# A change to a kernel

A Trainium2 kernel in raw Bass. Each change is traced through the code before it is run; then its result is given, and at the end why.

## The inputs

The reference program's inputs, by name, type and shape:

~~~text
x: float32 [6250, 128]
src: int32 [106250]
dst: int32 [106250]
edge_attr_64: float32 [106250, 64]
edge_weight: float32 [106250]
L0_gnn_We1: float32 [64, 128]
L0_gnn_be1: float32 [128]
L0_gnn_We2: float32 [128, 128]
L0_gnn_be2: float32 [128]
L0_gnn_Wt: float32 [1, 128]
L0_gnn_bt: float32 [128]
L0_gnn_Wn1: float32 [256, 128]
L0_gnn_bn1: float32 [128]
L0_gnn_Wn2: float32 [128, 128]
L0_gnn_bn2: float32 [128]
~~~

## The kernel

This version passes the check below. Parts that the changes do not touch are left out, as marked.

~~~python
from contextlib import ExitStack
import concourse.bass as bass
from concourse import mybir
ALU = mybir.AluOpType
ACT = mybir.ActivationFunctionType
AX_X = mybir.AxisListType.X
F32 = mybir.dt.float32
BF16 = mybir.dt.bfloat16
I32 = mybir.dt.int32
DVE_ENGINE = mybir.EngineType.DVE
PE_ENGINE = mybir.EngineType.PE
ACT_ENGINE = mybir.EngineType.Activation
P = 128
TILES = 4
GE = TILES * P
SG = 4
SE = SG * GE
W = 64
EPS = 1e-5
NEWTON = 3
NEWTON_START = 0x5f375a86
RSTD_STEPS = 3 + 3 * NEWTON
BT = 4
XCH = 2
RING = 4
PAIR = 2
PE2 = PAIR * GE
EF_LAG, MSG_LAG, H_LAG, SUM_LAG, ADD_LAG, SUPER_LAG = 1, 2, 3, 3, 4, 6
RAW, RAW_BEFORE = 8, 4
ORDER = [0, 2, 1, 3]
SRC_AT = 7
def gnn_kernel(nc, x, src, dst, edge_attr, edge_weight, We1, be1, We2, be2, Wt, bt, Wn1, bn1, Wn2, bn2, out):
    N, C = x.shape
    E, F = edge_attr.shape
    SUPERS = 1 + E // SE
    G = SUPERS * SG
    SHARED = SUPERS * SE - E
    PAIRS = G // PAIR
    BODY = 4
    SLOTS = PAIR * BODY
    TURNS = SUPERS // 2
    SPAN_TABLES = 4
    SUFFIX_STEPS = next(n for n in range(16) if 1 << n >= SUPERS)
    STEPS = PAIRS + SUPER_LAG - 1
    ROWS = [P, G - P]
    BN = BT * P
    FULL = N // BN
    LAST = N - FULL * BN
    BLOCKS = [(P, BT)] * FULL + [(LAST, 1)]
    CHUNKS = FULL // XCH
    JOBS = BLOCKS + [(P, BT)] * RAW_BEFORE
    ZERO = -(-(N + W) // len(BLOCKS))
    assert C == P and F == 64 and E % SE and SUPERS % 2 == 0 and P < G <= 2 * P
    assert FULL % XCH == 0 and 0 < LAST <= P and 0 < SHARED <= GE
    assert TILES * C == BT * C and BT * C == BN and RAW == 2 * SG == SLOTS and RAW_BEFORE == SG
    table = nc.dram_tensor("node_table", (N, C), F32).ap()
    spans_dram = nc.dram_tensor("spans_dram", (G, 2), I32).ap()
    with ExitStack() as ctx:
        def sb(name, shape, dt=F32):
            return ctx.enter_context(nc.sbuf_tensor(name, shape, dt))
        def psum(name, shape):
            return ctx.enter_context(nc.psum_tensor(name, shape, F32))
        def sem(name):
            return ctx.enter_context(nc.semaphore(name))
# ... lines 65 to 74 left out
        staged_own = sb("staged_own", [P, 3, BT * C])
        raw_own = sb("raw_own", [P, RAW - RAW_BEFORE, GE])
        acc = sb("acc", [P, 2, N + W])
        sums, counts = acc[:, 0, :], acc[:, 1, :]
# ... lines 79 to 83 left out
        src_e = sb("src_e", [P, G, TILES], I32)
        raw_e = sb("raw_e", [P, RAW, TILES], I32)
        dst_e = sb("dst_e", [P, G, TILES])
        dst_more = sb("dst_more", [P, TILES])
# ... lines 88 to 108 left out
        raw_rows = ([h[:, SLOTS - RAW_BEFORE + g, :] for g in range(RAW_BEFORE)]
                    + [raw_own[:, g, :] for g in range(RAW - RAW_BEFORE)])
        raw_pairs = [h[:, 4:6, :], h[:, 6:8, :], raw_own[:, 0:2, :], raw_own[:, 2:4, :]]
        xT = efw[:, :, :].rearrange("p a (b t n) -> p (a b) t n", b=2, t=BT)
# ... lines 113 to 116 left out
        psS = psum("psS", [P, 512])
        psE = psum("psE", [P, 2, GE])
        psM = psum("psM", [P, PAIR, GE])
        pair_sums = psS[:, 0:PAIR * W].rearrange("p (q w) -> p q w", q=PAIR)
        y_ps = psS[:, PAIR * W:PAIR * W + 2 * C]
        last_sums = [psS[:, 0:W], psT[:, 0:W]]
        xT_banks = [psT[:, :], psS[:, :]]
        table_banks = [psE[:, 0, :], psE[:, 1, :], psM[:, 0, :], psM[:, 1, :]]
        end_banks = [psM[:, 0, 0:C], psE[:, 1, 0:C], psH[:, 0, 0:C], psH[:, 1, 0:C]]
        ids_banks = [[psH[:, 0, :], psH[:, 1, :]], [psM[:, 0, :], psM[:, 1, :]]]
        raw_bank = psS[:, :]
        raw_xT = onehot[:, 1, :, :].rearrange("p t w -> p (t w)")
        wn1_in, weights_in, late_in, src_in, dst_in = (
            sem(n) for n in ("wn1_in", "weights_in", "late_in", "src_in", "dst_in"))
        x_in = [sem(f"x_in{i}") for i in range(CHUNKS + 1)]
        table_out = [sem(f"table_out{i}") for i in range(3)]
        span_out, spans_in = sem("span_out"), sem("spans_in")
        ea_in = [sem(f"ea_in{i}") for i in range(2)]
        ew_in = [sem(f"ew_in{i}") for i in range(2)]
        raw_e_in = [sem(f"raw_e_in{i}") for i in range(3)]
        raw_in = [sem(f"raw_in{i}") for i in range(RAW)]
        gather_in = [sem(f"gather_in{i}") for i in range(BODY)]
        last_gather_in = [sem(f"last_gather_in{i}") for i in range(1 + TILES)]
        y_out = sem("y_out")
        ident_ready, zero_ready, window_ids_ready, tables_zero = (
            sem(n) for n in ("ident_ready", "zero_ready", "window_ids_ready", "tables_zero"))
        xT_ps, xT_ready, table_ps, table_ready = (sem(n) for n in ("xT_ps", "xT_ready", "table_ps", "table_ready"))
        raw_xT_ps, raw_xT_ready, raw_ps, raw_ready = (
            sem(n) for n in ("raw_xT_ps", "raw_xT_ready", "raw_ps", "raw_ready"))
        src_cast, dst_cast, dst_moved = sem("src_cast"), sem("dst_cast"), sem("dst_moved")
        dst_shifted = sem("dst_shifted")
        src_ps, dst_ps, src_e_ready, dst_e_ready = (
            sem(n) for n in ("src_ps", "dst_ps", "src_e_ready", "dst_e_ready"))
        span_found, span_ready, spans_ready = (sem(n) for n in ("span_found", "span_ready", "spans_ready"))
        eaT_ps, eaT_ready, h1_ps, h1_ready, tw_ready = (
            sem(n) for n in ("eaT_ps", "eaT_ready", "h1_ps", "h1_ready", "tw_ready"))
        ef_ps, efw_ready, msg_ps, pre_ready, h_ready = (
            sem(n) for n in ("ef_ps", "efw_ready", "msg_ps", "pre_ready", "h_ready"))
        onehot_ready, hits_ready, last_counted = (sem(n) for n in ("onehot_ready", "hits_ready", "last_counted"))
        sum_ps, sums_ready, acc_added, y_copied = (
            sem(n) for n in ("sum_ps", "sums_ready", "acc_added", "y_copied"))
        last_pre, last_h = sem("last_pre"), sem("last_h")
        more_first, more_onehot, more_moved, more_hits, more_counted, more_sum, more_added = (
            sem(n) for n in ("more_first", "more_onehot", "more_moved", "more_hits", "more_counted", "more_sum",
                             "more_added"))
        staged, lowest_step, mean_var_ready = sem("staged"), sem("lowest_step"), sem("mean_var_ready")
        end_ps, end_y = sem("end_ps"), sem("end_y")
        mean_var = sb("mean_var", [P, BT + 1, 2])
        var, half, rstd, shift = (sb(n, [P, BT + 1]) for n in ("var", "half", "rstd", "shift"))
        bits = sb("bits", [P, BT + 1], I32)
        class Room:
            def __init__(self, name, rows, n, at, free, bank, sums, counts, y, x_at):
                self.rows, self.bank, self.sums, self.counts, self.y, self.x_at = rows, bank, sums, counts, y, x_at
                self.at = at
                self.stats = sb(f"{name}_stats", [rows, n, 6])
                self.y_ps, self.y_ready, self.stats_ready, self.moments_ready = (
                    sem(f"{name}_{what}") for what in ("y_ps", "y_ready", "stats_ready", "moments_ready"))
                self.rstd_step, self.shift_ready, self.y_done = (
                    sem(f"{name}_{what}") for what in ("rstd_step", "shift_ready", "y_done"))
                self.free = free
        def tiled(a):
            return a.rearrange("p (t c) -> p t c", c=C)
# ... lines 179 to 184 left out
        def by_block(a):
            return a[0:FULL * BN].rearrange("(b p t) c -> p b (t c)", p=P, t=BT), a[FULL * BN:N]
# ... lines 187 to 189 left out
        def wait(eng, semaphore, value):
            if not (isinstance(value, int) and value <= 0):
                eng.wait_ge(semaphore, value)
        def wait_table(eng):
            for r, n in enumerate((RING, RING, len(BLOCKS) - 2 * RING)):
                eng.wait_ge(table_out[r], 16 * n)
        def live(i, k, lag):
            return not isinstance(i, int) or 0 <= i * BODY + k - lag < PAIRS
        def upto(n):
            return min(n, PAIRS) if isinstance(n, int) else n
        def super_at(i, k):
            return i * 2 + (k - SUPER_LAG) // 2
        def super_live(i, k):
            return k % 2 == 0 and (not isinstance(i, int) or 0 <= super_at(i, k) < SUPERS)
        def super_place(k):
            return (k - SUPER_LAG) * PAIR % SLOTS
        checked = {}
        def straight_line(eng, step, finish):
            for s in range(STEPS):
                if s == BODY:
                    eng.wait_ge(spans_ready, SPAN_TABLES)
                    eng.nop(nofuse=True)
                step(s // BODY, s % BODY)
                finish(s // BODY, s % BODY)
        def main_loop(eng, engine, step, finish, end, held):
# ... lines 215 to 218 left out
            eng.wait_ge(spans_ready, SPAN_TABLES)
            eng.nop(nofuse=True)
            most = nc.values_load(widest_all[0:1, 0:1], engines=(engine,), min_val=0, max_val=N - 1)
            with eng.If(most < W):
# ... lines 223 to 245 left out
        STAGE, TILE, Y, SCALE, ROWS_AT = 0, 1, 3, 0, 1
        def count_blocks(eng, name):
            blocks = eng.alloc_register(name)
            eng.reg_mov(blocks, 0)
            return blocks
        def lowest_of(engine, i):
            return nc.values_load(lowest[0:1, bass.ds(i * 2 - 2, 1)], engines=(engine,), min_val=0, max_val=N - 1)
        def finish_one(eng, blocks, low, work, last):
            b = eng.snap(blocks, min_val=0, max_val=FULL)
            with eng.If(low - b * BN >= BN):
                work(eng.snap(blocks, min_val=0, max_val=FULL - 1))
                if last:
                    eng.reg_add(blocks, blocks, 1)
        def widest_of(engine, m):
            return nc.values_load(widest[0:1, bass.ds(m, 1)], engines=(engine,), min_val=0, max_val=N - 1)
        def span_of(engine, g):
            return (nc.values_load(spans[0:1, bass.ds(g, 1), 0], engines=(engine,), min_val=0, max_val=N - 1),
                    nc.values_load(spans[0:1, bass.ds(g, 1), 1], engines=(engine,), min_val=0, max_val=N - 1))
        def least_of(engine, g):
            return nc.values_load_multi_w_load_instructions(
                spans[0:1, bass.ds(g, PAIR), 0], engines=(engine,), min_val=0, max_val=N - 1,
                skip_runtime_bounds_check_because="the least of the group's nodes, which the inputs bound")[1]
        def by_group(a):
            return [a[E - SE:E].rearrange("(g e) -> g e", e=GE),
                    a[0:(P - SG) * GE].rearrange("(g e) -> g e", e=GE),
                    a[(P - SG) * GE:(G - SG) * GE].rearrange("(g e) -> g e", e=GE)]
# ... lines 272 to 279 left out
        N_WEIGHTS = len(loads_act) + len(loads_sp)
        @block.sync
        def _(sp):
            def load_x(c):
                sp.dma_start(x_sb[:, c * XCH:(c + 1) * XCH, :],
                             x_blocks[:, c * XCH:(c + 1) * XCH, :]).then_inc(x_in[c], 16)
            def load_rows(tile, a, landed):
                last, first, second = by_group(a)
                for to, of in ((tile[0:SG, 0, :], last), (tile[SG:P, 0, :], first), (tile[0:ROWS[1], 1, :], second)):
                    sp.dma_start(to, of).then_inc(landed, 16)
            def load_edges(slot, start):
                sp.dma_start(ea[slot][:, :, :],
                             edge_attr[bass.ds(start, SE), :].rearrange("(g p j) f -> p g (j f)", p=P, j=TILES))\
                    .then_inc(ea_in[slot], 16)
            def load_weights_of(slot, start):
                sp.dma_start(ew[slot][:, :, :].rearrange("p g e -> p (g e)"),
                             edge_weight[bass.ds(start, SE)].rearrange("(a e) -> a e", a=1).to_broadcast([P, SE]))\
                    .then_inc(ew_in[slot], 16)
            def load_raw_e(n, a, b):
                part = src[E - SE:E] if a < SG else src[0:SE]
                sp.dma_start(raw_e[:, a:b, :], part.rearrange("(g p j) -> p g j", p=P, j=TILES)
                             [:, a % SG:(b - 1) % SG + 1, :]).then_inc(raw_e_in[n], 16)
            load_raw_e(0, 0, 2)
# ... lines 303 to 313 left out
            for b, (rows, n) in enumerate(BLOCKS):
                sp.wait_ge(table_ready, b + 1)
                sp.dma_start(table_blocks[:, b, :] if b < FULL else table_last,
                             table_sb[b][0:rows, 0:n * C]).then_inc(table_out[min(b // RING, 2)], 16)
                if b == RING:
# ... lines 319 to 337 left out
        def _(pool):
            pool.memset(ident[:, :], 0.0).then_inc(ident_ready, 1)
            pool.wait_ge(ident_ready, 1)
            pool.affine_select(out=ident[:, :], in_=ident[:, :], compare_op=ALU.not_equal, fill=1.0,
                               base=0, pattern=[[-1, P]], channel_multiplier=1).then_inc(ident_ready, 1)
            pool.iota(window_ids[:, :], pattern=[[1, W]], base=0, channel_multiplier=0,
                      allow_small_or_imprecise_dtypes=True).then_inc(window_ids_ready, 1)
            pool.memset(zero_c[:, :], 0.0).then_inc(zero_ready, 1)
            def gather_rows(to, rows, index, landed):
                pool.indirect_dma_start(to, None, rows, bass.IndirectOffsetOnAxis(index, 0)).then_inc(landed, 16)
            for g in range(RAW):
                if g % 2 == 0 and g <= SG:
                    pool.wait_ge(raw_e_in[g // 2], 16)
                for t in range(TILES):
                    gather_rows(raw_rows[g][:, t * C:(t + 1) * C], x, raw_e[:, g, ORDER[t]:ORDER[t] + 1], raw_in[g])
            pool.wait_ge(src_e_ready, 2)
            wait_table(pool)
            for p in range(RAW // PAIR, PAIRS):
                if p >= RAW // PAIR + BODY:
                    pool.wait_ge(pre_ready, p - (BODY - 1))
                    pool.nop(nofuse=True)
                if p > RAW // PAIR:
                    pool.wait_ge(gather_in[(p - 1) % BODY], (p - 1) // BODY * (16 * TILES * PAIR))
                    pool.nop(nofuse=True)
                for q in range(PAIR):
                    for t in range(TILES):
                        if p < PAIRS - 1:
                            landed = gather_in[p % BODY]
                        else:
                            landed = last_gather_in[0 if q == 0 else 1 + t]
                        gather_rows(gathered[:, p % BODY * PAIR + q, t * C:(t + 1) * C], table,
                                    src_e[:, p * PAIR + q, t:t + 1], landed)
        @block.scalar
        def _(act):
            for to, of in loads_first:
                act.dma_start(to, of).then_inc(wn1_in, 16)
            for to, of in loads_act:
                act.dma_start(to, of).then_inc(weights_in, 16)
            act.wait_ge(zero_ready, 1)
            nc.scalar.activation(shift[:, 0:1], zero_c[:, :], ACT.Sigmoid).then_inc(full.y_done, 1)
            def zero_counts(b):
                at = slice(b * ZERO, min(N + W, (b + 1) * ZERO))
                nc.scalar.activation(counts[:, at], zero_c[:, :].to_broadcast([P, at.stop - at.start]), ACT.Copy)\
                    .then_inc(tables_zero, 1)
            for b, (rows, n) in enumerate(JOBS):
                act.wait_ge(xT_ps, b + 1)
                wait(act, table_ps, b - (RING - 1))
                nc.scalar.activation(xT[:, b % RING, 0:n, 0:rows],
                                     xT_banks[b % 2].rearrange("p (t n) -> p t n", t=BT)[:, 0:n, 0:rows],
# ... lines 387 to 391 left out
            def copy_sums(g, k):
                act.wait_ge(sum_ps, g + 1)
                nc.scalar.activation(found[:, k % BODY, :, 0, :], pair_sums, ACT.Copy).then_inc(sums_ready, 1)
            def copy_last_sums(q):
                act.wait_ge(sum_ps, PAIRS + q)
                nc.scalar.activation(found[:, (PAIRS - 1) % BODY, q, 0, :], last_sums[q], ACT.Copy)\
                    .then_inc(sums_ready, 1)
            def relu(at):
                return nc.scalar.activation(at, at, ACT.Relu)
            def last_step(at):
                act.wait_ge(last_pre, 1)
                relu(h[:, at, :]).then_inc(last_h, 1)
                copy_sums(PAIRS - 2, PAIRS - 2)
                for t in range(TILES):
                    act.wait_ge(last_pre, 2 + t)
                    relu(h[:, at + 1, t * C:(t + 1) * C]).then_inc(last_h, 1)
                    if t == TILES // 2 - 1:
                        copy_last_sums(0)
                copy_last_sums(1)
            def copy_raw(n):
                act.wait_ge(raw_xT_ps, n + 1)
                nc.scalar.activation(raw_xT, raw_bank, ACT.Copy).then_inc(raw_xT_ready, 1)
            def step(i, k):
                s = i * BODY + k
                if s >= PAIRS + 2:
                    if s == PAIRS + 2:
                        last_step((PAIRS - 1) % BODY * PAIR)
                    return
                if live(i, k, ADD_LAG):
                    copy_sums(s - ADD_LAG, k - ADD_LAG)
                if TILE < k <= TILE + BT // 2 and 1 <= i < TURNS:
                    if k == TILE + 1:
                        low["now"] = lowest_of(ACT_ENGINE, i)
                    finish_one(act, blocks, low["now"], lambda b: copy_tiles((k - TILE - 1) * 2), False)
                if live(i, k, H_LAG):
                    g = s - H_LAG
                    at = g % BODY * PAIR
                    act.wait_ge(pre_ready, g + 1)
                    relu(h[:, at:at + PAIR, :].rearrange("p q e -> p (q e)")).then_inc(h_ready, 1)
                if live(i, k, 0):
                    act.wait_ge(eaT_ps, s + 1)
                    nc.scalar.activation(eaT[:, k % 2, :], psT[:, :], ACT.Copy).then_inc(eaT_ready, 1)
                if s < RAW - RAW_BEFORE - 1:
                    copy_raw(s)
                if s == 0:
                    act.wait_ge(table_out[0], 16 * RING)
                    relu_h1(s)
                if s == 1:
                    act.wait_ge(table_out[1], 16 * RING)
                if live(i, k, 0):
                    if s < BODY:
                        for n in ([], [0], [1], [2, 3])[s]:
                            weigh(n)
                    else:
                        weigh(s)
                    if s:
                        relu_h1(s)
                if s == RAW - RAW_BEFORE - 2:
                    copy_raw(s + 1)
            def weigh(s):
                if s % 2 == 0:
                    act.wait_ge(ew_in[s // 2 % 2], s // BODY * 16 + 16)
                wait(act, efw_ready, s - 1)
                nc.scalar.activation(
                    tw[:, s % 2, :].rearrange("c (o i m) -> c o i m", o=2, i=2),
                    ew[s // 2 % 2][:, s % 2 * PAIR:(s % 2 + 1) * PAIR, :]
                    .rearrange("c q (p i o) -> c o i (q p)", i=2, o=2),
                    ACT.Sigmoid, bias=bt_c[:, :], scale=wt_c[:, :]).then_inc(tw_ready, 1)
            def relu_h1(s):
                act.wait_ge(h1_ps, s + 1)
                nc.scalar.activation(h1[:, s % 2, :], psH[:, :, :].rearrange("p r e -> p (r e)"), ACT.Relu,
                                     bias=be1_c[:, :]).then_inc(h1_ready, 1)
            def copy_tiles(t):
                nc.scalar.activation(y_rows[:, t:t + 2, :].rearrange("p t c -> p (t c)"), y_ps, ACT.Copy)\
                    .then_inc(y_copied, 1)
            def make_rows(room, b, tiles):
                act.wait_ge(room.shift_ready, b + 1)
                act.nop(nofuse=True)
                for t in tiles:
                    nc.scalar.activation(room.x_at(b, t, 1).rearrange("p a c -> p (a c)"), room.y[:, t, :],
                                         ACT.Identity, bias=shift[:, t:t + 1], scale=rstd[:, t:t + 1])\
                        .then_inc(room.y_done, 1)
            def make_block(b):
                make_rows(full, b, range(BT))
                store_block(b)
            def store_block(b):
                act.wait_ge(full.y_done, b * BT + (BT + full.free))
                act.dma_start(out_blocks[:, bass.ds(b, 1), :], x_sb[:, bass.ds(b, 1), :]).then_inc(y_out, 16)
            def finish(i, k):
                if k == ROWS_AT and 2 <= i <= TURNS:
                    finish_one(act, blocks, low["now"], make_block, True)
# ... lines 483 to 494 left out
        def _(pe):
            def transpose_ids(a, b):
                rows = ids_f[0:ROWS[b], a, b, :].rearrange("g (p j) -> g j p", j=TILES)
                for q, j in enumerate(ORDER):
                    mm = nc.tensor.transpose(ids_banks[a][b][:, q * P:q * P + ROWS[b]], rows[:, j, :],
                                             ident[0:ROWS[b], 0:ROWS[b]])
                mm.then_inc((src_ps, dst_ps)[a], 1)
            def transpose_x(b):
                rows, n = JOBS[b]
                if b >= len(BLOCKS):
                    pe.wait_ge(raw_in[b - len(BLOCKS)], 16 * TILES)
                elif b % XCH == 0:
                    pe.wait_ge(x_in[b // XCH], 16)
                wait(pe, xT_ready, b - 1)
                of = x_sb[0:rows, b, :] if b < len(BLOCKS) else raw_rows[b - len(BLOCKS)]
                for q in range(n):
                    mm = nc.tensor.transpose(xT_banks[b % 2][:, q * P:q * P + rows],
                                             of[:, q * C:(q + 1) * C], ident[0:rows, 0:rows])
                mm.then_inc(xT_ps, 1)
            def multiply_x(b):
                rows, n = JOBS[b]
                pe.wait_ge(xT_ready, b + 1)
                wait(pe, table_ready, b - 3)
                for q in range(n):
                    mm = nc.tensor.matmul(table_banks[b % 4][0:rows, q * P:(q + 1) * P], xT[:, b % RING, q, 0:rows],
                                          wn1[:, 0, :], start=True, stop=True)
                mm.then_inc(table_ps, 1)
# ... lines 522 to 541 left out
            def more_windows(m, s, k, wide):
                with pe.If(wide >= W):
                    wait(pe, efw_ready, upto(s - EF_LAG))
                    if isinstance(m, int) and m == SUPERS - 1:
                        pe.wait_ge(last_h, 1 + TILES)
                    else:
                        pe.wait_ge(h_ready, s - (SUPER_LAG - 2))
                    for q in range(SG):
# ... lines 550 to 561 left out
            def multiply_tile(rows, room, at, bank):
                nc.tensor.matmul(bank, room.sums[:, at], wn2[:, :], start=True, stop=False)
                return nc.tensor.matmul(bank, room.counts[:, at], bn2_all[:, :], start=False, stop=True)
            def node_tiles(b, t):
                if t == 0:
                    pe.wait_ge(staged, b * 2 + 2)
                    pe.nop(nofuse=True)
                for q in range(2):
                    mm = multiply_tile(P, full, slice((t + q) * P, (t + q + 1) * P), y_ps[:, q * C:(q + 1) * C])
                if t + 2 == BT:
                    mm.then_inc(full.y_ps, 1)
            def add_up(to, k, q, t):
                return nc.tensor.matmul(to, h[:, (k - SUM_LAG) % BODY * PAIR + q, t * C:(t + 1) * C],
                                        onehot[:, (k - SUM_LAG) % 2, q * TILES + t, :],
                                        start=(t == 0), stop=(t == TILES - 1))
            def step(i, k):
                s = i * BODY + k
                if checked[PE_ENGINE] and super_live(i, k):
                    more_windows(super_at(i, k), s, k, widest_of(PE_ENGINE, super_at(i, k)))
                raw = isinstance(i, int) and i == 0
                if k == TILE and not (isinstance(i, int) and not 1 <= i < TURNS):
                    low["now"] = lowest_of(PE_ENGINE, i)
                if raw and k == 3:
# ... lines 585 to 597 left out
                if raw and k == 0:
                    pe.wait_ge(dst_moved, 2)
                    pe.wait_ge(table_ready, len(JOBS) - 1)
                    for r in range(2):
                        transpose_ids(1, r)
                late_sums = isinstance(i, int) and s in (SUM_LAG, PAIRS + 1)
                if not late_sums:
                    sums_step(i, k, s)
                if live(i, k, MSG_LAG):
                    g = s - MSG_LAG
                    if isinstance(i, int) and g == PAIRS - 1:
                        pe.wait_ge(pre_ready, PAIRS - 1)
                    if raw and k == MSG_LAG:
                        pe.wait_ge(dst_e_ready, 2)
                    pe.wait_ge(efw_ready, g + 1)
                    for q in range(PAIR):
                        for t in range(TILES):
                            of = slice((t * PAIR + q) * P, (t * PAIR + q + 1) * P)
                            mm = nc.tensor.matmul(psM[:, q, t * P:(t + 1) * P], efw[:, (k - MSG_LAG) % 2, of],
                                                  wn1[:, 1, :], start=True, stop=True)
                    mm.then_inc(msg_ps, 1)
                if raw and k == SUM_LAG:
                    pe.wait_ge(raw_ready, RAW - RAW_BEFORE)
                if late_sums:
                    sums_step(i, k, s)
                if live(i, k, 0):
                    pe.wait_ge(eaT_ready, s + 1)
                    if raw and k == 0:
                        pe.wait_ge(src_e_ready, 2)
                    for a in range(2):
                        mm = nc.tensor.matmul(psH[:, a, :], we1[a * F:(a + 1) * F, :],
                                              eaT[a * F:(a + 1) * F, k % 2, :], start=True, stop=True)
                    mm.then_inc(h1_ps, 1)
                if raw and k in (0, 2):
                    raw_product(k)
                if live(i, k, EF_LAG):
                    if raw and k == EF_LAG:
                        pe.wait_ge(table_ready, len(JOBS))
                        pe.wait_ge(h1_ready, 1)
                    if isinstance(i, int) and s - EF_LAG == PAIRS - 1:
                        pe.wait_ge(h1_ready, PAIRS)
                    for r in range(2):
                        mm = nc.tensor.matmul(psE[:, r, :], we2[:, :], h1[:, (k - EF_LAG) % 2, r * GE:(r + 1) * GE],
                                              start=True, stop=True)
                    mm.then_inc(ef_ps, 1)
                if raw and k == 1:
                    raw_product(1)
                if raw and k == 2:
                    raw_transposes(3)
            def sums_step(i, k, s):
                if live(i, k, SUM_LAG) and not (isinstance(i, int) and s - SUM_LAG == PAIRS - 1):
                    pe.wait_ge(h_ready, s - SUM_LAG + 1)
                if TILE <= k < TILE + BT // 2 and not (isinstance(i, int) and not 1 <= i < TURNS):
                    finish_one(pe, blocks, low["now"], lambda b: node_tiles(b, (k - TILE) * 2), k > TILE)
                if live(i, k, SUM_LAG):
                    g = s - SUM_LAG
                    if isinstance(i, int) and g == PAIRS - 1:
                        sum_last(k)
                    else:
                        for q in range(PAIR):
                            for t in range(TILES):
                                mm = add_up(pair_sums[:, q, :], k, q, t)
                        mm.then_inc(sum_ps, 1)
            def sum_last(k):
                pe.wait_ge(sums_ready, PAIRS - 1)
                for q in range(PAIR):
                    for t in range(TILES):
                        pe.wait_ge(last_h, 1 if q == 0 else 2 + t)
                        mm = add_up(last_sums[q], k, q, t)
                    mm.then_inc(sum_ps, 1)
                    if q == 0 and not checked[PE_ENGINE]:
                        multiply_counts()
            def multiply_counts():
                pe.wait_ge(last_counted, 2 * PAIR)
                nc.tensor.matmul(last.bank[0:LAST, 0:C], counts[:, FULL * BN:N], bn2_all[:, :], start=True, stop=False)
                b = pe.snap(blocks, min_val=0, max_val=FULL)
                with pe.If(b < FULL):
                    b = pe.snap(blocks, min_val=0, max_val=FULL - 1)
                    pe.wait_ge(staged, b * 2 + 1)
                    pe.nop(nofuse=True)
                    for t in range(BT):
                        nc.tensor.matmul(end_banks[t], staged_counts[:, t * P:(t + 1) * P], bn2_all[:, :],
                                         start=True, stop=False)
            def raw_transposes(n):
                pe.wait_ge(raw_in[RAW_BEFORE + n], 16 * TILES)
                wait(pe, raw_ready, n)
                for q in range(TILES):
                    mm = nc.tensor.transpose(raw_bank[:, q * P:(q + 1) * P],
                                             raw_rows[RAW_BEFORE + n][:, q * C:(q + 1) * C], ident[:, :])
                mm.then_inc(raw_xT_ps, 1)
            def raw_product(n):
                pe.wait_ge(raw_xT_ready, n + 1)
                for q in range(TILES):
                    mm = nc.tensor.matmul(raw_bank[:, q * P:(q + 1) * P], raw_xT[:, q * P:(q + 1) * P],
                                          wn1[:, 0, :], start=True, stop=True)
                mm.then_inc(raw_ps, 1)
            def finish(i, k):
                pass
            def finish_all(b):
                pe.wait_ge(staged, b * 2 + 2)
                pe.nop(nofuse=True)
                for q in range(BT):
                    at = slice(q * P, (q + 1) * P)
                    mm = multiply_tile(P, full, at, full.bank[:, at])
                mm.then_inc(full.y_ps, 1)
            def end():
# ... lines 704 to 710 left out
                with pe.If(b < FULL):
                    b = pe.snap(blocks, min_val=0, max_val=FULL - 1)
                    pe.wait_ge(staged, b * 2 + 2)
                    pe.nop(nofuse=True)
                    for t in range(BT):
                        nc.tensor.matmul(end_banks[t], staged_sums[:, t * P:(t + 1) * P], wn2[:, :],
                                         start=False, stop=True).then_inc(end_ps if t < BT - 1 else full.y_ps, 1)
                    with pe.If(b < FULL - 1):
                        with pe.Fori(b + 1, FULL) as b:
# ... lines 720 to 723 left out
        def _(dve):
            def cast(a, rows, b, done):
                nc.vector.tensor_copy(ids_f[0:ROWS[b], a, b, :], rows[0:ROWS[b], b, :]).then_inc(done, 1)
            def spread(ids, a, b, ready):
                nc.vector.tensor_copy(ids[:, b * P:b * P + ROWS[b], :].rearrange("p g q -> p q g"),
                                      ids_banks[a][b].rearrange("p (q g) -> p q g", q=TILES)[:, :, 0:ROWS[b]])\
                    .then_inc(ready, 1)
            def find_spans(b):
                for n, op in enumerate((ALU.min, ALU.max)):
                    nc.vector.tensor_reduce(span_f[0:ROWS[b], b, n:n + 1], ids_f[0:ROWS[b], 1, b, :], AX_X, op)\
                        .then_inc(span_found, 1)
            def move_ids(b):
                nc.vector.tensor_scalar(ids_f[0:ROWS[b], 1, b, :], ids_f[0:ROWS[b], 1, b, :],
                                        span_f[0:ROWS[b], b, 0:1], None, ALU.subtract).then_inc(dst_shifted, 1)
            def add_bias(to, bank):
                rows, n = to.shape[0], to.shape[1] // C
                return nc.vector.tensor_tensor(
                    tiled(to), tiled(bank[0:rows, 0:n * C]),
                    bn1_all[0:rows, :].rearrange("p (a c) -> p a c", a=1).to_broadcast([rows, n, C]), ALU.add)
            def add_bias_of(b):
                rows, n = JOBS[b]
                dve.wait_ge(table_ps, b + 1)
                add_bias(table_sb[b][0:rows, 0:n * C] if b < len(BLOCKS) else raw_rows[b - len(BLOCKS)],
                         table_banks[b % 4]).then_inc(table_ready, 1)
            def find_lowest():
# ... lines 749 to 802 left out
            def dst_of(g):
                return dst_e[:, bass.ds(g, 1), :].rearrange("p a t -> p (a t)")
            def find_hits(to, dst_at):
                tiles = to.shape[1]
                return nc.vector.tensor_tensor(
                    to, window_ids[:, :].rearrange("p (a w) -> p a w", a=1).to_broadcast([P, tiles, W]),
                    dst_at.rearrange("p (t a) -> p t a", a=1).to_broadcast([P, tiles, W]), ALU.is_equal)
            def add_tiles(to, hot):
                return nc.vector.tensor_reduce(to, hot.rearrange("p t w -> p w t"), AX_X, ALU.add)
            def add_at(to, lo, what):
                at = to[:, bass.ds(lo, W)]
                return nc.vector.tensor_tensor(at, at, what, ALU.add)
            def add_found(lo, place, q):
                at = acc[:, :, bass.ds(lo, W)]
                return nc.vector.tensor_tensor(at, at, found[:, place, q, :, :], ALU.add)
            def more_windows(m, s, wide):
                with dve.If(wide >= W):
                    dve.wait_ge(acc_added, upto(s - ADD_LAG) * PAIR)
                    if isinstance(s, int) and s > PAIRS + 1:
                        dve.wait_ge(last_counted, 2 * PAIR)
                    for q in range(SG):
                        lo, hi = span_of(DVE_ENGINE, m * SG + q)
                        with dve.If(hi - lo >= W):
# ... lines 826 to 828 left out
                            dve.wait_ge(more_first, dve.snap(wide_groups, min_val=1))
                            dve.nop(nofuse=True)
                            with dve.Fori(lo + W, hi + 1, W) as at:
                                dve.reg_add(windows, windows, 1)
# ... lines 833 to 846 left out
            def make_pre(to, of, rows):
                return nc.vector.tensor_tensor(to, of, rows, ALU.add)
            def hot(g, k, q):
                find_hits(onehot[:, (k - MSG_LAG) % 2, q * TILES:(q + 1) * TILES, :],
                          dst_e[:, bass.ds(g * PAIR + q, 1), :].rearrange("p a t -> p (a t)")).then_inc(onehot_ready, 1)
            def hits(g, k):
                dve.wait_ge(onehot_ready, (g + 1) * PAIR)
                nc.vector.tensor_reduce(
                    found[:, (k - MSG_LAG) % BODY, :, 1, :],
                    onehot[:, (k - MSG_LAG) % 2, :, :].rearrange("p (q t) w -> p q w t", q=PAIR), AX_X, ALU.add)\
                    .then_inc(hits_ready, 1)
            def second_layer(g, k):
                dve.wait_ge(ef_ps, g + 1)
                nc.vector.scalar_tensor_tensor(efw[:, (k - EF_LAG) % 2, :],
                                               psE[:, :, :].rearrange("p r e -> p (r e)"), be2_c[:, :],
                                               tw[:, (k - EF_LAG) % 2, :], ALU.add, ALU.mult)\
                    .then_inc(efw_ready, 1)
            def pre(g, i, k):
                place = (k - MSG_LAG) % BODY
                at = slice(place * PAIR, (place + 1) * PAIR)
                dve.wait_ge(msg_ps, g + 1)
                if isinstance(g, int) and g < RAW // PAIR:
                    rows = raw_pairs[g]
                    if g < RAW_BEFORE // PAIR:
                        dve.wait_ge(table_ready, len(BLOCKS) + (g + 1) * PAIR)
                    else:
                        dve.wait_ge(raw_ready, (g + 1) * PAIR - RAW_BEFORE)
                else:
                    rows = gathered[:, at, :]
                    dve.wait_ge(gather_in[place], (i - 1 if k < MSG_LAG else i) * (16 * TILES * PAIR))
                make_pre(h[:, at, :], psM[:, :, :], rows).then_inc(pre_ready, 1)
            def step(i, k):
                s = i * BODY + k
                if isinstance(i, int) and s == RAW - RAW_BEFORE - 1:
                    add_raw_bias(s)
                if checked[DVE_ENGINE] and super_live(i, k):
                    more_windows(super_at(i, k), s, widest_of(DVE_ENGINE, super_at(i, k)))
                    if isinstance(i, int) and super_at(i, k) == SUPERS - 1:
                        stage_first_counts()
                if isinstance(i, int) and s > PAIRS:
                    last_step(s)
                    return
                if live(i, k, ADD_LAG):
                    g = s - ADD_LAG
                    lows = ahead.pop(k) if k in ahead else least_of(DVE_ENGINE, g * PAIR)
                    dve.wait_ge(sums_ready, g + 1)
                    wait(dve, acc_added, g * PAIR)
                    add_found(lows[0], (k - ADD_LAG) % BODY, 0).then_inc(acc_added, 1)
                if live(i, k, MSG_LAG):
                    g = s - MSG_LAG
                    if isinstance(g, int) and g == 0:
                        dve.wait_ge(dst_e_ready, 2)
                    hot(g, k, 0)
                if live(i, k, ADD_LAG):
                    g = s - ADD_LAG
                    dve.wait_ge(acc_added, g * PAIR + 1)
                    add_found(lows[1], (k - ADD_LAG) % BODY, 1).then_inc(acc_added, 1)
                if live(i, k, MSG_LAG):
                    hot(s - MSG_LAG, k, 1)
                    hits(s - MSG_LAG, k)
                if isinstance(i, int) and s == PAIRS:
                    dve.wait_ge(sum_ps, PAIRS - 2)
                    for q in range(PAIR):
                        hot(PAIRS - 1, k + 1, q)
                    hits(PAIRS - 1, k + 1)
                    second_layer(PAIRS - 1, k)
                    pre(PAIRS - 2, i, k)
                    return
                if isinstance(i, int) and s == 0:
                    for r in range(2):
                        dve.wait_ge(dst_ps, 1 + r)
                        spread(dst_e, 1, r, dst_e_ready)
                    add_raw_bias(0)
                if live(i, k, MSG_LAG):
                    pre(s - MSG_LAG, i, k)
                if isinstance(i, int) and s == 2:
                    add_raw_bias(2)
                if live(i, k, EF_LAG):
                    if isinstance(i, int) and s < ADD_LAG:
                        dve.wait_ge(tw_ready, s - EF_LAG + 1)
                    second_layer(s - EF_LAG, k)
                if isinstance(i, int) and s == 1:
                    add_raw_bias(1)
                    find_lowest()
                if k < BODY - 1 and live(i, k + 1, ADD_LAG):
                    ahead[k + 1] = least_of(DVE_ENGINE, (s + 1 - ADD_LAG) * PAIR)
            last_lows = {}
            def last_step(s):
                at = (PAIRS - 1) % BODY * PAIR
                if s == PAIRS + 1:
# ... lines 937 to 945 left out
                    for n in range(2 * PAIR):
                        if n == 0:
                            dve.wait_ge(acc_added, (g + 1) * PAIR)
                        else:
                            dve.wait_ge(last_counted, n)
                        g, q = PAIRS - 2 + n // PAIR, n % PAIR
# ... lines 952 to 967 left out
            def add_sums(g, q):
                dve.wait_ge(sums_ready, g + 1 if g < PAIRS - 1 else g + 1 + q)
                dve.wait_ge(acc_added, g * PAIR + q)
                add_at(sums, last_lows[g][q], found[:, g % BODY, q, 0, :]).then_inc(acc_added, 1)
            def pre_tile(at, t):
                of = slice(t * C, (t + 1) * C)
                dve.wait_ge(last_gather_in[1 + t], 16)
                make_pre(h[:, at, of], psM[:, 1, of], gathered[:, at, of]).then_inc(last_pre, 1)
            def add_raw_bias(n):
                dve.wait_ge(raw_ps, n + 1)
                add_bias(raw_rows[RAW_BEFORE + n], raw_bank).then_inc(raw_ready, 1)
            blocks = count_blocks(dve, "dve_blocks")
            def stage_one(b, to, of):
                nc.vector.tensor_copy(to.rearrange("c (t p) -> c t p", t=BT),
                                      of[:, bass.ds(b * BN, BN)].rearrange("c (p t) -> c t p", t=BT))\
                    .then_inc(staged, 1)
            def stage(b):
                stage_one(b, staged_counts, counts)
                stage_one(b, staged_sums, sums)
            def stage_first_counts():
                b = dve.snap(blocks, min_val=0, max_val=FULL)
                with dve.If(b < FULL):
                    dve.wait_ge(last_counted, 2 * PAIR)
                    dve.nop(nofuse=True)
                    stage_one(dve.snap(blocks, min_val=0, max_val=FULL - 1), staged_counts, counts)
            def make_y(room, b, n, product):
                nc.vector.scalar_tensor_tensor(room.y, room.x_at(b, 0, n), 2.0, product,
                                               ALU.mult, ALU.add).then_inc(room.y_ready, 1)
                dve.wait_ge(room.y_ready, b + 1)
                dve.nop(nofuse=True)
                for t in range(n):
                    nc.vector.bn_stats(room.stats[:, t, :], room.y[:, t, :]).then_inc(room.stats_ready, 1)
            def moments(room, b, n):
                dve.wait_ge(room.stats_ready, b * n + n)
                dve.nop(nofuse=True)
                for t in range(n):
                    nc.vector.bn_aggr(mean_var[0:room.rows, room.at, :][:, t, :], room.stats[:, t, :])\
                        .then_inc(room.moments_ready, 1)
                dve.wait_ge(room.moments_ready, b * n + n)
            def start_scale(room, b, at):
                nc.vector.tensor_scalar(var[0:room.rows, at], mean_var[0:room.rows, at, 1], EPS, None, ALU.add)\
                    .then_inc(room.rstd_step, 1)
                dve.wait_ge(room.rstd_step, b * RSTD_STEPS + 1)
                nc.vector.tensor_scalar(bits[0:room.rows, at], var[0:room.rows, at].bitcast(I32), 1, None,
                                        ALU.logical_shift_right).then_inc(room.rstd_step, 1)
                dve.wait_ge(room.rstd_step, b * RSTD_STEPS + 2)
                nc.vector.tensor_scalar(rstd[0:room.rows, at].bitcast(I32), bits[0:room.rows, at], -1.0,
                                        float(NEWTON_START), ALU.mult, ALU.add).then_inc(room.rstd_step, 1)
            def newton(room, b, at, n):
                before = b * RSTD_STEPS + (3 + 3 * n)
                to, own, x = half[0:room.rows, at], rstd[0:room.rows, at], var[0:room.rows, at]
                dve.wait_ge(room.rstd_step, before)
                nc.vector.tensor_tensor(to, own, x, ALU.mult).then_inc(room.rstd_step, 1)
                dve.wait_ge(room.rstd_step, before + 1)
                nc.vector.scalar_tensor_tensor(to, to, -0.5, own, ALU.mult, ALU.mult).then_inc(room.rstd_step, 1)
                dve.wait_ge(room.rstd_step, before + 2)
                nc.vector.scalar_tensor_tensor(own, to, 1.5, own, ALU.add, ALU.mult).then_inc(room.rstd_step, 1)
            def find_shift(room, b, at):
                dve.wait_ge(room.rstd_step, b * RSTD_STEPS + RSTD_STEPS)
                nc.vector.scalar_tensor_tensor(shift[0:room.rows, at], mean_var[0:room.rows, at, 0], -1.0,
                                               rstd[0:room.rows, at], ALU.mult, ALU.mult).then_inc(room.shift_ready, 1)
            def scale(room, b, at):
                start_scale(room, b, at)
                for m in range(NEWTON):
                    newton(room, b, at, m)
                find_shift(room, b, at)
            def make_row(room, b, t):
                nc.vector.tensor_scalar(room.x_at(b, t, 1), room.y[:, t:t + 1, :],
                                        rstd[0:room.rows, room.at][:, t:t + 1], shift[0:room.rows, room.at][:, t:t + 1],
                                        ALU.mult, ALU.add).then_inc(room.y_done, 1)
            def block_y(b):
                dve.wait_ge(y_copied, b * 2 + 2)
                dve.nop(nofuse=True)
                make_y(full, b, BT, y_rows)
            def block_scale(b):
                moments(full, b, BT)
                scale(full, b, full.at)
            low = {}
            def finish(i, k):
                if k == SCALE and not (isinstance(i, int) and not 2 <= i <= TURNS):
                    finish_one(dve, blocks, lowest_of(DVE_ENGINE, i - 1), block_scale, True)
                if k == STAGE and not (isinstance(i, int) and not 1 <= i < TURNS):
                    wait(dve, acc_added, i * SLOTS - SLOTS)
                    low["now"] = lowest_of(DVE_ENGINE, i)
                    finish_one(dve, blocks, low["now"], stage, False)
                if k == Y and not (isinstance(i, int) and not 1 <= i < TURNS):
                    finish_one(dve, blocks, low["now"], block_y, False)
            def y_of(b):
                dve.wait_ge(full.y_ps, b + 1)
                dve.nop(nofuse=True)
                make_y(full, b, BT, tiled(full.bank[:, :]))
            def end_tile(b, t):
                return nc.vector.scalar_tensor_tensor(full.y[:, t:t + 1, :], full.x_at(b, t, 1), 2.0,
                                                      tiled(end_banks[t]), ALU.mult, ALU.add)
            def last_y():
                dve.wait_ge(last.y_ps, 1)
                make_y(last, 0, 1, tiled(last.bank[0:LAST, 0:C]))
                moments(last, 0, 1)
            def finish_all(b):
                stage(b)
                y_of(b)
                moments(full, b, BT)
                scale(full, b, full.at)
# ... lines 1071 to 1110 left out
_INS = ['x', 'src', 'dst', 'edge_attr_64', 'edge_weight', 'L0_gnn_We1', 'L0_gnn_be1', 'L0_gnn_We2', 'L0_gnn_be2',
        'L0_gnn_Wt', 'L0_gnn_bt', 'L0_gnn_Wn1', 'L0_gnn_bn1', 'L0_gnn_Wn2', 'L0_gnn_bn2']
_OUT = ((6250, 128), 'float32')
def kernel(**inputs):
# ... lines 1115 to 1120 left out
    for name in _INS:
        a = _np.ascontiguousarray(inputs[name])
        arrays[f"in_{name}"] = a
        args.append(nc.dram_tensor(f"in_{name}", a.shape, _mybir.dt.from_np(a.dtype), kind="ExternalInput").ap())
    shape, dtype = _OUT
    args.append(nc.dram_tensor("out_y", shape, _mybir.dt.from_np(_np.dtype(dtype)), kind="ExternalOutput").ap())
# ... lines 1127 to 1130 left out
~~~

## The check

Each version is built for the chip and then run in the instruction-level simulator with its race detector on. The run must end, and the outputs must be finite and agree with the reference within bounds. A version can fail by a data race, a semaphore race, a deadlock, NaN or inf, wrong values, a read of memory that it has not written, or a refusal by the build. The simulator fills memory that was never written with NaN and refuses most reads of bytes that still belong to an earlier tile. The race detector takes semaphore waits and drains, with what follows from them, as order. Queue order serves between TensorE's matmuls and transposes, except in the row-tile case below; on another engine it does not order a compute instruction's write after an earlier compute instruction's read, whatever the distance. It also counts as data races, when nothing orders them, two engines on one PSUM bank and 32-partition quadrant, reads included; two matmuls from different row tiles of one tiling mode into one bank and quadrant; and two Pool instructions in which different Q7 cores both read or both write the same 16 partitions, the cores being counted from each operand's start partition. A wait on an engine's compute instruction covers its earlier compute instructions. Most reads of SBUF or PSUM bytes last written under another tensor's name are refused, padding included.

## Change 1, to the kernel above

~~~diff
--- before.py
+++ after.py
@@ -29,6 +29,7 @@
 RAW, RAW_BEFORE = 8, 4
 ORDER = [0, 2, 1, 3]
 SRC_AT = 7
+PART = (5, PAIR * TILES - 5)
 def gnn_kernel(nc, x, src, dst, edge_attr, edge_weight, We1, be1, We2, be2, Wt, bt, Wn1, bn1, Wn2, bn2, out):
     N, C = x.shape
     E, F = edge_attr.shape
@@ -135,7 +136,7 @@
         ew_in = [sem(f"ew_in{i}") for i in range(2)]
         raw_e_in = [sem(f"raw_e_in{i}") for i in range(3)]
         raw_in = [sem(f"raw_in{i}") for i in range(RAW)]
-        gather_in = [sem(f"gather_in{i}") for i in range(BODY)]
+        gather_in = [[sem(f"gather_in{i}_{part}") for part in range(2)] for i in range(BODY)]
         last_gather_in = [sem(f"last_gather_in{i}") for i in range(1 + TILES)]
         y_out = sem("y_out")
         ident_ready, zero_ready, window_ids_ready, tables_zero = (
@@ -356,13 +357,10 @@
                 if p >= RAW // PAIR + BODY:
                     pool.wait_ge(pre_ready, p - (BODY - 1))
                     pool.nop(nofuse=True)
-                if p > RAW // PAIR:
-                    pool.wait_ge(gather_in[(p - 1) % BODY], (p - 1) // BODY * (16 * TILES * PAIR))
-                    pool.nop(nofuse=True)
                 for q in range(PAIR):
                     for t in range(TILES):
                         if p < PAIRS - 1:
-                            landed = gather_in[p % BODY]
+                            landed = gather_in[p % BODY][0 if q * TILES + t < PART[0] else 1]
                         else:
                             landed = last_gather_in[0 if q == 0 else 1 + t]
                         gather_rows(gathered[:, p % BODY * PAIR + q, t * C:(t + 1) * C], table,
@@ -621,6 +619,7 @@
                 if late_sums:
                     sums_step(i, k, s)
                 if live(i, k, 0):
+                    follow_gathers(s, 0)
                     pe.wait_ge(eaT_ready, s + 1)
                     if raw and k == 0:
                         pe.wait_ge(src_e_ready, 2)
@@ -636,6 +635,7 @@
                         pe.wait_ge(h1_ready, 1)
                     if isinstance(i, int) and s - EF_LAG == PAIRS - 1:
                         pe.wait_ge(h1_ready, PAIRS)
+                    follow_gathers(s, 1)
                     for r in range(2):
                         mm = nc.tensor.matmul(psE[:, r, :], we2[:, :], h1[:, (k - EF_LAG) % 2, r * GE:(r + 1) * GE],
                                               start=True, stop=True)
@@ -678,6 +678,10 @@
                     for t in range(BT):
                         nc.tensor.matmul(end_banks[t], staged_counts[:, t * P:(t + 1) * P], bn2_all[:, :],
                                          start=True, stop=False)
+            def follow_gathers(s, part):
+                p = s - MSG_LAG
+                if isinstance(p, int) and RAW // PAIR <= p < PAIRS - 1:
+                    pe.wait_ge(gather_in[p % BODY][part], p // BODY * (16 * PART[part]))
             def raw_transposes(n):
                 pe.wait_ge(raw_in[RAW_BEFORE + n], 16 * TILES)
                 wait(pe, raw_ready, n)
@@ -873,7 +877,8 @@
                         dve.wait_ge(raw_ready, (g + 1) * PAIR - RAW_BEFORE)
                 else:
                     rows = gathered[:, at, :]
-                    dve.wait_ge(gather_in[place], (i - 1 if k < MSG_LAG else i) * (16 * TILES * PAIR))
+                    for part in range(2):
+                        dve.wait_ge(gather_in[place][part], (i - 1 if k < MSG_LAG else i) * (16 * PART[part]))
                 make_pre(h[:, at, :], psM[:, :, :], rows).then_inc(pre_ready, 1)
             def step(i, k):
                 s = i * BODY + k
~~~

### Trace

1. Hunks in order.
 - `PART = (5, 3)` is added.
 - `gather_in` becomes four slots of two semaphores, a net gain of four.
 - Pool loses its wait on pair p-1 and the nop behind it.
 - The first five gathers of a pair increment part 0, the other three part 1. The last pair keeps `last_gather_in`.
 - PE calls `follow_gathers(s, 0)` before the psH matmuls and `follow_gathers(s, 1)` before the psE matmuls.
 - The helper waits on pair s-2 when the pair is a Python integer.
 - DVE's `pre` waits on both parts.
 No buffer, bank, shape or memory operand changes.

2. Semaphore space. With N=6250, FULL=12 and CHUNKS=6, the printed lists with the two rooms come to roughly 110 names. Four more stay well below the 256 that the Trainium skill's overview gives.

3. Counts. A pair has eight gathers, numbered `q * TILES + t` = 0..7. Numbers 0..4 give part 0 80 units; 5..7 give part 1 48. The first table pair is p=4, slot 0: p//4=1, so the targets are 80 and 48. Pair 7 uses slot 3 with the same targets. Pair 8 returns to slot 0 and needs 160 and 96. Pairs 0..3 come from raw rows and increment none of these. Each slot therefore gains one full share per four pairs.

4. DVE targets. For k=2, 3 the factor is i and g=4i or 4i+1, so g//4=i. For k=0, 1 the factor is i-1 and g=4i-2 or 4i-1, so g//4=i-1. `place` equals g%4. G is a multiple of 8, so PAIRS is a multiple of 4; at s=PAIRS, k is 0 and pair PAIRS-2 gets i-1, its own quotient. Both parts are waited for in full before `make_pre` reads `gathered`. The DMA page warns that partial counts prove nothing about landing; each wait here asks for the whole total of its own part, so that hazard is closed.

5. Does the removed Pool wait leave a slot open? Pairs 4..7 gather into the four slots for the first time. For p=8 the remaining line is `pool.wait_ge(pre_ready, p - (BODY - 1))`, value 5, so pair 4's `make_pre` has finished reading slot 0. For p=12 the value is 9, and pair 8 is done. The last pair waits for `pre_ready` PAIRS-4, so pair PAIRS-5, the previous user of its slot, is consumed. The nop after this wait stays. The old wait carried only the landing of pair p-1 in another slot.

6. Do the increments for pair p and pair p+4 mix on one semaphore? Pool issues p+4 only after `pre(p)`, and that follows DVE's waits on both parts of p. For slot 0, all 80 and 48 units have landed before any unit of pair 8 can be issued. Two pairs never have gathers in flight on the same semaphore, although up to four pairs may be in flight together. The DMA page's warning about a shared semaphore does not bite.

7. Table and indices. Before pair 4 Pool still waits for `src_e_ready` 2 and `wait_table(pool)`. Later pairs are behind those waits in Pool's program. Removing the landing wait makes no table read earlier than the table stores.

8. Outstanding gathers. Pool may now issue pairs 4..7 together, 32 gathers. The eight raw groups already issue 32 with no landing wait among them, and some may remain in flight. The debugging page warns of too many descriptors for the carveout. At 128 rows each, 32 gathers are 4096 row transfers spread over the DMA engines; nothing printed turns that into a refusal, though the exact simultaneous maximum cannot be formed.

9. PE, first trips. At s=0..5, p is -2..3 and the helper does nothing. At s=6, p=4: part 0 is waited at 80 before psH and part 1 at 48 before psE. At s=10, p=8: 160 and 96. Calls under `live(i, k, 0)` end at s=PAIRS-1, p=PAIRS-3. The EF call also runs at s=PAIRS, p=PAIRS-2, whose gathers still use `gather_in`. At no point is p=PAIRS-1 waited for.

10. Can PE now close a cycle? At step s it needs pair s-2 issued, which needs `pre(s-6)` from DVE step s-4. Take s=10: pair 8 needs `pre(4)` at DVE step 6. That needs message 4 from PE step 6 and the gathers of pair 4. DVE step 6 adds pair 2, whose sums PE multiplies at step 5 and ACT copies at step 6. ACT step 5 needs h1 from PE step 5, and DVE step 5 needs ef from PE step 5. None needs PE step 10. The block work in `finish` also concerns earlier steps: `block_y` at k=3 needs copies that ACT makes at k=2 and 3 from PE products at k=1 and 2. For s=6, pair 4 needs no `pre_ready` at all. No cycle appears.

11. Could PE's wait itself be a semaphore race? PE increments `msg_ps` for p, then reaches `follow_gathers`. DVE may do `pre(p)` at once and Pool may issue p+4 before PE reaches its wait on p, so these later increments are not ordered after PE's wait. With p=4 the semaphore may hold 96 when PE asks for 80. By step 6 the five increments of pair 4 precede all those of pair 8, so only one set can first meet 80. `pre_ready` shows the same shape for an engine semaphore: later DVE increments may overtake Pool's wait on a lower value. A stricter treatment of DMA increments would object; the Trainium skill does not say. This remains an uncertainty.

12. Register-valued trips. In a loop whose i is a register, s is an expression and `isinstance(p, int)` skips the PE wait. DVE still waits for both parts, which carries correctness. `main_loop` is partly left out, but the helper's absolute counts do not depend on where peeling occurs. The multipliers 80 and 48 replace 128 in the same kind of expression.

13. Weighing. Totals, slot reuse and progress close. The riskiest access is Pool's rewrite of a `gathered` slot without the old landing wait; `pool.wait_ge(pre_ready, p - (BODY - 1))` closes it, with DVE's two full waits. The leading doubt is PE's wait lying unordered with the next increments of its slot, a possible semaphore race. The forecast is a pass.

Verdict before the run: it passes the check (chance of passing: 67 in 100).

### Result

The version passed the check. It also gave the right result on a Trainium2 chip.

## Why change 1 passed

A near version failed with a semaphore race:

~~~text
SemaphoreRace: PE (I-7035) waits for semaphore $132 gather_in0 >= 80, which can be met by Pool (I-424) (incremented it to 16), Pool (I-427) (incremented it to 32), Pool (I-430) (incremented it to 48), Pool (I-433) (incremented it to 64), Pool (I-436) (incremented it to 80) and also by Pool (I-433) (incremented it to 64), Pool (I-436) (incremented it to 80), Pool (I-439) (incremented it to 96), Pool (I-442) (incremented it to 112), Pool (I-445) (incremented it to 128): on hardware the wait may pass after either.
~~~

From that version to this one (the hunks that bear on the fault; one other is left out):

~~~diff
--- before.py
+++ after.py
@@ -30,4 +30,5 @@
 ORDER = [0, 2, 1, 3]
 SRC_AT = 7
+PART = (5, PAIR * TILES - 5)
 def gnn_kernel(nc, x, src, dst, edge_attr, edge_weight, We1, be1, We2, be2, Wt, bt, Wn1, bn1, Wn2, bn2, out):
     N, C = x.shape
@@ -136,5 +137,5 @@
         raw_e_in = [sem(f"raw_e_in{i}") for i in range(3)]
         raw_in = [sem(f"raw_in{i}") for i in range(RAW)]
-        gather_in = [sem(f"gather_in{i}") for i in range(BODY)]
+        gather_in = [[sem(f"gather_in{i}_{part}") for part in range(2)] for i in range(BODY)]
         last_gather_in = [sem(f"last_gather_in{i}") for i in range(1 + TILES)]
         y_out = sem("y_out")
@@ -360,5 +361,5 @@
                     for t in range(TILES):
                         if p < PAIRS - 1:
-                            landed = gather_in[p % BODY]
+                            landed = gather_in[p % BODY][0 if q * TILES + t < PART[0] else 1]
                         else:
                             landed = last_gather_in[0 if q == 0 else 1 + t]
@@ -619,5 +620,5 @@
                     sums_step(i, k, s)
                 if live(i, k, 0):
-                    follow_gathers(s, 5)
+                    follow_gathers(s, 0)
                     pe.wait_ge(eaT_ready, s + 1)
                     if raw and k == 0:
@@ -678,8 +679,8 @@
                         nc.tensor.matmul(end_banks[t], staged_counts[:, t * P:(t + 1) * P], bn2_all[:, :],
                                          start=True, stop=False)
-            def follow_gathers(s, tiles):
+            def follow_gathers(s, part):
                 p = s - MSG_LAG
                 if isinstance(p, int) and RAW // PAIR <= p < PAIRS - 1:
-                    pe.wait_ge(gather_in[p % BODY], (p // BODY - 1) * (16 * TILES * PAIR) + 16 * tiles)
+                    pe.wait_ge(gather_in[p % BODY][part], p // BODY * (16 * PART[part]))
             def raw_transposes(n):
                 pe.wait_ge(raw_in[RAW_BEFORE + n], 16 * TILES)
@@ -877,5 +878,6 @@
                 else:
                     rows = gathered[:, at, :]
-                    dve.wait_ge(gather_in[place], (i - 1 if k < MSG_LAG else i) * (16 * TILES * PAIR))
+                    for part in range(2):
+                        dve.wait_ge(gather_in[place][part], (i - 1 if k < MSG_LAG else i) * (16 * PART[part]))
                 make_pre(h[:, at, :], psM[:, :, :], rows).then_inc(pre_ready, 1)
             def step(i, k):
~~~

The easiest place to break was PE's new wait after only five of a pair's eight gathers. In the near version all eight increment one `gather_in[p % BODY]`, and PE waits for `(p // BODY - 1) * (16 * TILES * PAIR) + 16 * tiles`, which is 80 for the first table pair of slot 0. The message lists eight Pool instructions, I-424 to I-445, and two sets that reach 80: the first five and the last five. The DMA page says that the writes of DMAs are not ordered by queue and that an intermediate count does not tell which bytes have landed. The deciding rule: a wait races when it can also be met by an increment that is ordered neither after the wait nor after the increments that the wait counts.

The passing version selects `gather_in[p % BODY][0 if q * TILES + t < PART[0] else 1]`. Part 0 gets exactly 5 × 16 = 80 per pair and part 1 gets 3 × 16 = 48. PE waits for `p // BODY * (16 * PART[part])`, a complete total, so only one set can meet it. DVE waits for both totals before `make_pre` reads `gathered`.

Across reuse, Pool's `pool.wait_ge(pre_ready, p - (BODY - 1))` holds pair p+4 until `pre(p)` has finished, and that follows both DVE waits. Pair 8's increments therefore cannot stand in for pair 4's. This line also protects the slot once Pool's landing wait is gone.

The trace in hindsight. The forecast was right. Steps 3, 4 and 6 decided it: shares of 80 and 48, each wait a complete total, and no increment of pair p+4 before those of pair p have landed. Step 4 names the partial-count hazard that the near version met, and step 9 gives PE's waits at the full 80 and 48. The result settles step 11's doubt for this checker: later increments that may overtake PE's wait were not objected to. It also bears on steps 8 and 10: no descriptor refusal and no deadlock appeared in the simulator, and the separate chip run gave the right result. Step 12 rested partly on the left-out lines of `main_loop`.

To carry over. When a wait is added on some of several DMAs that share a semaphore, check that its value is the complete total of everything issued on that semaphore up to and including the awaited batch; a subset needs its own semaphore, unless the other increments are ordered after the wait or after the subset's increments. Then check that reuse is held back by a consumer that waited for that total.
